# A change to a kernel

A Trainium2 kernel in raw Bass. Each change is traced through the code before it is run; then its result is given, and at the end why.

## The inputs

From the reference program:

~~~python
kernel_name = 'mk_gnn_ffn_d1_gnn_r32_990c88'
~~~

The reference program's inputs, by name, type and shape:

~~~text
x: float32 [3125, 256]
src: int32 [50000]
dst: int32 [50000]
L0_gnn_Wq: float32 [256, 256]
L0_gnn_bq: float32 [256]
L0_gnn_Wk: float32 [256, 256]
L0_gnn_bk: float32 [256]
L0_gnn_Wv: float32 [256, 256]
L0_gnn_bv: float32 [256]
L0_gnn_Wo: float32 [256, 256]
L0_gnn_bo: float32 [256]
L0_gnn_W1: float32 [256, 512]
L0_gnn_b1: float32 [512]
L0_gnn_W2: float32 [512, 256]
L0_gnn_b2: float32 [256]
L0_gnn_bn1_g: float32 [256]
L0_gnn_bn1_b: float32 [256]
L0_gnn_bn2_g: float32 [256]
L0_gnn_bn2_b: float32 [256]
L0_ffn_router_w1: float32 [256, 128]
L0_ffn_router_b1: float32 [128]
L0_ffn_router_w2: float32 [128, 6]
L0_ffn_router_b2: float32 [6]
L0_ffn_expert_w1: float32 [6, 256, 256]
L0_ffn_expert_b1: float32 [6, 256]
L0_ffn_expert_w2: float32 [6, 256, 256]
L0_ffn_expert_b2: float32 [6, 256]
L0_ffn_expert_w3: float32 [6, 256, 256]
L0_ffn_expert_b3: float32 [6, 256]
~~~

## The kernel

This version passes the check below. Parts that the changes do not touch are left out, as marked.

~~~python
from contextlib import ExitStack
import concourse.bass as bass
from concourse import mybir
F32 = mybir.dt.float32
BF16 = mybir.dt.bfloat16
I32 = mybir.dt.int32
ALU = mybir.AluOpType
ACT = mybir.ActivationFunctionType
X = mybir.AxisListType.X
P = 128
N = 3125
D = 256
DC = D // P
HEADS = 8
HD = D // HEADS
E = 50000
NT = -(-N // P)
NTAIL = N - (NT - 1) * P
ET = -(-E // P)
ETAIL = E - (ET - 1) * P
SB = 16
BATCHES = -(-(ET + NT - 1) // SB)
STEPS = BATCHES * SB
TC = 98
TCH = -(-ET // TC)
TB = 4
ROW = D + HEADS
HOME = ROW + HEADS
AGG = HOME
G = 4
NG = SB // G
PARTS = 3
RING = 3
BANKS = 3
BIG = 1e30
FAR = 65536.0
EPS = 1e-5
NEG_SLOPE = 0.2
NC = 448
NCH = -(-N // NC)
NCT = N - (NCH - 1) * NC
FF = 512
FC = FF // P
NEXP = 6
RH = 128
S = 2 * P
ETILES = (2 * N + NEXP * (S - 1)) // S
SLOTC = ETILES * S // P
EMAX = -(-N // S)
WEXP = 2 * DC * D + 2 * DC
def bcast(ap, shape):
    return ap.to_broadcast(shape)
def in_pairs(eng, n, body, peel=1):
    for j in range(min(2 * peel, n)):
        body(j, j % 2)
    if n // 2 > peel:
        with eng.Fori(peel, n // 2) as i:
            body(i * 2, 0)
            body(i * 2 + 1, 1)
    if n % 2 and n > 2 * peel:
        body(n - 1, 0)
class Alloc:
    def __init__(self, nc, ctx, phase):
        self.nc, self.ctx, self.phase = nc, ctx, phase
    def sb(self, name, shape, dt=F32):
        return self.ctx.enter_context(self.nc.sbuf_tensor(f"{self.phase}_{name}", shape, dt))
    def ps(self, name, shape, dt=F32):
        return self.ctx.enter_context(self.nc.psum_tensor(f"{self.phase}_{name}", shape, dt))
    def sem(self, name):
        return self.ctx.enter_context(self.nc.semaphore(f"{self.phase}_{name}"))
def apart(eng, passed):
    eng.sem_inc(passed, 1)
class Chain:
    def __init__(self, eng, sem):
        self.eng, self.sem, self.n = eng, sem, 0
    def link(self, ins):
        self.mark(ins)
        self.join()
    def mark(self, ins):
        ins.then_inc(self.sem, 1)
        self.n = self.n + 1
    def join(self):
        self.eng.wait_ge(self.sem, self.n)
# ... lines 84 to 107 left out
    def _(sp):
        def store_row(j, k):
            sp.wait_ge(row_ready, j + 1)
            sp.dma_start(io["table"][bass.ds(j * P, P), :], qkv[:, k, 2 * D:]).then_inc(row_out[k], 16)
        in_pairs(sp, NT, store_row)
        sp.wait_ge(row_out[0], 16 * ((NT + 1) // 2))
        sp.wait_ge(row_out[1], 16 * (NT // 2))
    @block.gpsimd
    def _(pool):
        def keep_xnT(j, k):
            pool.wait_ge(xnT_ready, j + 1)
            apart(pool, go)
            nc.gpsimd.tensor_copy(xnT[:, :, bass.ds(j * P, P)],
                                  xnT_ring[:, k, :].rearrange("p (c n) -> p c n", c=DC)).then_inc(xnT_kept, 1)
        in_pairs(pool, NT, keep_xnT)
    @block.scalar
    def _(act):
        def normalize(j, k):
            if not isinstance(j, int) or j >= 2:
                act.wait_ge(xnT_done, j - 1)
                apart(act, act_passed)
            row = bass.ds(j, 1)
            nc.scalar.activation(xn[:, k, :], xN[:, row, :].rearrange("p a d -> p (a d)"), ACT.Identity,
                                 bias=offset[:, row], scale=rstd[:, row]).then_inc(xn_ready, 1)
        def evacuate(j, k):
            act.wait_ge(xnT_done, j + 1)
            if not isinstance(j, int) or j >= 2:
                act.wait_ge(xnT_kept, j - 1)
                act.wait_ge(qkv_done, j - 1)
            nc.scalar.copy(xnT_ring[:, k, :], psT[k][:, 0:D]).then_inc(xnT_ready, 1)
        def keep_s(j, k):
            act.wait_ge(row_ready, j + 1)
            apart(act, act_passed)
            nc.scalar.copy(sTab[:, bass.ds(j, 1), :].rearrange("p a h -> p (a h)"), qkv[:, k, 3 * D:]).then_inc(s_kept, 1)
        def step(j, k):
            evacuate(j, k)
            normalize(j + 2, k)
            keep_s(j - 2, k)
# ... lines 146 to 168 left out
        def heads(j, k):
            c.n = base + 2 * j
            dve.wait_ge(qkv_done, j + 1)
            if not isinstance(j, int) or j >= 2:
                dve.wait_ge(row_out[k], (j - k) * 8)
                dve.wait_ge(s_kept, j - 1)
            c.link(nc.vector.tensor_tensor(qkv[:, k, 0:3 * D], psQKV[k][:, 0:3 * D], bias[:], ALU.add))
            c.link(nc.vector.scalar_tensor_tensor(qk[:, k, :], qkv[:, k, 0:D], float(HD) ** -0.5, qkv[:, k, D:2 * D], ALU.mult, ALU.mult))
            nc.vector.tensor_reduce(qkv[:, k, 3 * D:], qk[:, k, :].rearrange("p (h c) -> p h c", h=HEADS), X, ALU.add).then_inc(row_ready, 1)
# ... lines 178 to 180 left out
        def transpose(j, k):
            pe.wait_ge(xn_ready, j + 1)
            if not isinstance(j, int) or j >= 2:
                pe.wait_ge(xnT_ready, j - 1)
            for c in range(DC):
                last = nc.tensor.transpose(psT[k][:, c * P:(c + 1) * P], xn[:, k, c * P:(c + 1) * P], ident[:])
            last.then_inc(xnT_done, 1)
# ... lines 188 to 197 left out
        def step(j, k):
            if not isinstance(j, int) or j + 1 < NT:
                transpose(j + 1, 1 - k)
            product(j, k)
        in_pairs(pe, NT, step)
def plan_steps(nc, a, io, keep, plan, nodes, home):
# ... lines 204 to 257 left out
    LASTP = ET - 1 - (TCH - 1) * TC
# ... lines 259 to 297 left out
    def _(act):
        act.wait_ge(var_ready, 1)
        nc.scalar.activation(xstd[:], xvar[:], ACT.Sqrt).then_inc(std_ready, 1)
# ... lines 301 to 371 left out
        c.mark(nc.vector.tensor_scalar(plan["through"][:], t1[:], -1.0, BIG, ALU.add, ALU.mult))
# ... lines 373 to 390 left out
def load_dense_weights(nc, sp, sem, io, wts):
    for name, key in (("Wo", "wo"), ("W1", "w1"), ("W2", "w2"), ("router_w1", "rw1")):
        sp.dma_start(wts[key][:], io[name].rearrange("(c p) n -> p c n", p=P)).then_inc(sem, 16)
    sp.dma_start(wts["rw2"][:], io["router_w2"]).then_inc(sem, 16)
# ... lines 395 to 402 left out
def run_steps(nc, a, io, keep, plan, home, wts, vself):
    ident, sTab = keep["ident"], keep["sTab"]
    rows = [a.sb(f"rows{i}", [P, SB, AGG]) for i in range(RING)]
    away = a.sb("away", [P, 2, G, P], BF16)
    hot16 = a.sb("hot16", [P, RING, NG, G, P], BF16)
    hotT = a.sb("hotT", [P, 2, G, P], BF16)
    sParts = a.sb("s_parts", [P, NT + 1, PARTS, HEADS], BF16)
# ... lines 410 to 417 left out
    ends = a.sb("ends", [P, 2, SB])
    ahead = [a.sb(f"ahead{i}", [HEADS, SB + 1]) for i in range(RING)]
    behind = a.sb("behind", [HEADS, SB + 1])
    join = a.sb("join_max", [HEADS, 2, SB])
# ... lines 422 to 431 left out
    change = a.sb("change", [1, HEADS])
    ident16 = a.sb("ident16", [P, P], BF16)
    dst = plan["dst"]
    early = vself[:].rearrange("p j d -> p (j d)")
    dstB = early[:, 0:2 * TB * P].rearrange("p (k b s h) -> p k b s h", k=2, b=TB, h=HEADS)
    dstTs, differs = (early[:, n * 2 * TB * P:(n + 1) * 2 * TB * P].rearrange("p (k b e) -> p k b e", k=2, b=TB) for n in (1, 2))
    psHot = [a.ps(f"psHot{i}", [P, G, P], BF16) for i in range(2)]
    psD = a.ps("psD", [P, SB, PARTS * HEADS])
    psHome = [a.ps(f"psHome{i}", [P, 512]) for i in range(BANKS)]
    psJoin = a.ps("psJoin", [P, 512])
    psS = psJoin[:, 0:P]
    psM = psS.rearrange("p (s h) -> p s h", h=HEADS)
    psEnds = psJoin[0:HEADS, 128:128 + 2 * SB].rearrange("p (q s) -> p q s", q=2)
    psOuter = psJoin[:, 192:192 + 2 * SB].rearrange("p (q s) -> p q s", q=2)
    psWas = psJoin[0:1, 256:256 + HEADS]
    psRatio = psJoin[:, 320:320 + HEADS]
    psExp = a.ps("psExp", [P, SB, HEADS])
    psDT = [psHome[i][:].rearrange("p (b e) -> p b e", e=P) for i in range(2)]
    dstB_ready = a.sem("dstB_ready")
    dT_done = a.sem("dT_done")
    dT_copied = a.sem("dT_copied")
    differs_ready = a.sem("differs_ready")
    edge_ready = a.sem("edge_ready")
    gathered = [[a.sem(f"gathered{i}_{g}") for g in range(NG)] for i in range(RING)]
    weights_in = a.sem("weights_in")
    start = a.sem("start")
    away_ready = a.sem("away_ready")
    home_hot_ready = a.sem("home_hot_ready")
    hot_ready = a.sem("hot_ready")
    hotT_done = a.sem("hotT_done")
    hotT_ready = a.sem("hotT_ready")
    sd_done = a.sem("sd_done")
    sd_ready = a.sem("sd_ready")
    ss_ready = a.sem("ss_ready")
    ssT_done = a.sem("ssT_done")
    ssT_ready = a.sem("ssT_ready")
    ends_ready = a.sem("ends_ready")
    ends_done = a.sem("ends_done")
    join_ready = a.sem("join_ready")
    outer_done = a.sem("outer_done")
    runT_ready = a.sem("runT_ready")
    run_done = a.sem("run_done")
    arg_ready = a.sem("arg_ready")
    exp_ready = a.sem("exp_ready")
    was_ready = a.sem("was_ready")
    ratio_ready = a.sem("ratio_ready")
    change_ready = a.sem("change_ready")
    change_done = a.sem("change_done")
    rescaled = a.sem("rescaled")
    msg_ready = a.sem("msg_ready")
    home_done = a.sem("home_done")
    home_added = a.sem("home_added")
    chain = a.sem("dve_chain")
    act_passed = a.sem("act_passed")
    block = a.ctx.enter_context(nc.Block())
    def past(b, first=1):
        return not isinstance(b, int) or b >= first
    def more(b, n):
        return not isinstance(b, int) or b + n < BATCHES
    def in_rounds(eng, body):
        for b in range(BATCHES):
            body(b, b % RING, b // RING)
    def windows(engine, b, g):
        _, w = nc.values_load_multi_w_load_instructions(
            plan["windowI"][0:1, bass.ds(b * SB + g * G, G)], engines=[engine], min_val=0, max_val=NT,
            skip_runtime_bounds_check_because="a step minus its tile is a window")
        return w
    @block.gpsimd
    def _(pool):
        for b in range(BATCHES):
            for s in range(SB):
                if b >= RING and s % G == 0:
                    pool.wait_ge(home_done, (b - RING) * SB + s + G)
                pool.indirect_dma_start(rows[b % RING][:, s, 0:ROW], None, io["table"],
                                        bass.IndirectOffsetOnAxis(plan["srcI"][:, b * SB + s:b * SB + s + 1], 0)).then_inc(gathered[b % RING][s // G], 16)
    @block.sync
    def _(sp):
        load_dense_weights(nc, sp, weights_in, io, wts)
        sp.wait_ge(start, 3)
        sp.dma_start(vself[:], io["table"].rearrange("(j p) n -> p j n", p=P)[:, :, 0:D]).then_inc(weights_in, 16)
        sp.wait_ge(weights_in, 16 * (15 + 2 * NEXP))
    groups = [range(b, min(b + TB, BATCHES)) for b in range(0, BATCHES, TB)]
    def spread_heads(g):
        k, n = g % 2, len(groups[g])
        cols = dst[:, groups[g][0] * SB:(groups[g][-1] + 1) * SB].rearrange("p (b s) -> p b s", s=SB)
        nc.scalar.copy(dstB[:, k, 0:n, :, :], bcast(cols.unsqueeze(3), [P, n, SB, HEADS])).then_inc(dstB_ready, 1)
    def run_edges(act):
        spread_heads(0)
        spread_heads(1)
        for g, members in enumerate(groups):
            k, n = g % 2, len(members)
            act.wait_ge(dT_done, g + 1)
            if g >= 2:
                act.wait_ge(differs_ready, g - 1)
            nc.scalar.copy(dstTs[:, k, 0:n, :], psDT[k][:, 0:n, :]).then_inc(dT_copied, 1)
            if g + 2 < len(groups):
                spread_heads(g + 2)
            act.wait_ge(differs_ready, g + 1)
            nc.scalar.activation(plan["edgeBack"][:, members[0]:members[-1] + 1, P - 1:0:-1], differs[:, k, 0:n, 0:P - 1],
                                 ACT.Copy, scale=-BIG).then_inc(edge_ready, 1)
    @block.scalar
    def _(act):
        def make_hot(x, k, g):
            if past(x, RING):
                act.wait_ge(hotT_done, x * NG - RING * NG + g + 1)
            apart(act, act_passed)
            for s in range(G):
                last = nc.scalar.activation(away[:, g % 2, s, :], plan["iota"][:], ACT.Abs, bias=plan["negRel"][:, bass.ds(x * SB + g * G + s, 1)])
            last.then_inc(away_ready, 1)
            act.wait_ge(away_ready, x * NG + g + 1)
            nc.scalar.activation(hot16[:, k, g, :, :], away[:, g % 2, :, :], ACT.Relu, bias=1.0, scale=-1.0).then_inc(hot_ready, 1)
        def copy_scores(x, k, r):
            for g in range(NG):
                act.wait_ge(gathered[k][g], r * (16 * G) + 16 * G)
            if past(x):
                act.wait_ge(arg_ready, x)
            nc.scalar.copy(ss[:], rows[k][:, :, D:ROW]).then_inc(ss_ready, 1)
        def copy_scores_T(x):
            act.wait_ge(ssT_done, x + 1)
            nc.scalar.copy(ssT[:], psS).then_inc(ssT_ready, 1)
        def copy_hot(x, g):
            act.wait_ge(hotT_done, x * NG + g + 1)
            if past(x) or g >= 2:
                act.wait_ge(sd_done, x * NG + g - 1)
            nc.scalar.copy(hotT[:, g % 2, :, :], psHot[g % 2][:]).then_inc(hotT_ready, 1)
        def exponent(x, k):
            act.wait_ge(was_ready, x + 1)
            nc.scalar.activation(ratio[:], wasr[:], ACT.Exp).then_inc(ratio_ready, 1)
            act.wait_ge(arg_ready, x + 1)
            nc.scalar.activation(psExp[:], ar[:], ACT.Exp).then_inc(exp_ready, 1)
            nc.scalar.activation(rows[k][:, :, D:ROW], ar[:], ACT.Exp).then_inc(exp_ready, 1)
        def home_hot(b, k, g):
            if past(b) or g >= 2:
                act.wait_ge(home_done, b * SB + g * G - G)
            act.wait_ge(hot_ready, b * NG + g + 1)
            nc.scalar.copy(hotHome[:, g % 2, :, :], hot16[:, k, g, :, :]).then_inc(home_hot_ready, 1)
        def batch(b, k, r):
            x, kx = b + 1, (k + 1) % RING
            home_hot(b, k, 1)
            if more(b, 1):
                copy_hot(x, 0)
                copy_hot(x, 1)
            home_hot(b, k, 2)
            if more(b, 1):
                copy_scores(x, kx, r + (k + 1) // RING)
                copy_scores_T(x)
            if more(b, 2):
                make_hot(b + 2, (k + 2) % RING, 0)
            if more(b, 1):
                copy_hot(x, 2)
                copy_hot(x, 3)
            home_hot(b, k, 3)
            if more(b, 2):
                make_hot(b + 2, (k + 2) % RING, 1)
            if more(b, 1):
                exponent(x, kx)
                home_hot(x, kx, 0)
            if more(b, 2):
                make_hot(b + 2, (k + 2) % RING, 2)
                make_hot(b + 2, (k + 2) % RING, 3)
        run_edges(act)
        for g in range(NG):
            make_hot(0, 0, g)
        for g in range(NG):
            copy_hot(0, g)
        copy_scores(0, 0, 0)
        copy_scores_T(0)
        make_hot(1, 1, 0)
        make_hot(1, 1, 1)
        exponent(0, 0)
        home_hot(0, 0, 0)
        make_hot(1, 1, 2)
        make_hot(1, 1, 3)
        in_rounds(act, batch)
    LINKS = 15
    @block.vector
    def _(dve):
        c = Chain(dve, chain)
        nc.vector.tensor_copy(ident16[:], ident[:]).then_inc(start, 1)
        c.link(nc.vector.tensor_copy(sParts[:, :, 0, :], sTab[:]))
        c.link(nc.vector.tensor_tensor(sRest[:], sTab[:], sParts[:, :, 0, :], ALU.subtract))
        c.link(nc.vector.tensor_copy(sParts[:, :, 1, :], sRest[:]))
        c.link(nc.vector.tensor_tensor(sRest[:], sRest[:], sParts[:, :, 1, :], ALU.subtract))
        nc.vector.tensor_copy(sParts[:, :, 2, :], sRest[:]).then_inc(start, 1)
        c.mark(nc.vector.memset(ahead[RING - 1][:, SB:SB + 1], -BIG))
        c.mark(nc.vector.memset(behind[:, SB:SB + 1], -BIG))
        for g, members in enumerate(groups):
            k, n = g % 2, len(members)
            dve.wait_ge(dT_copied, g + 1)
            if g >= 2:
                dve.wait_ge(edge_ready, g - 1)
                c.join()
            nc.vector.tensor_tensor(differs[:, k, 0:n, 0:P - 1], dstTs[:, k, 0:n, 1:P], dstTs[:, k, 0:n, 0:P - 1], ALU.not_equal).then_inc(differs_ready, 1)
            dve.wait_ge(differs_ready, g + 1)
            c.mark(nc.vector.tensor_scalar(plan["edge"][:, members[0]:members[-1] + 1, 1:P], differs[:, k, 0:n, 0:P - 1], -BIG, None, ALU.mult))
        dve.wait_ge(edge_ready, len(groups))
        c.join()
        apart(dve, start)
        base = c.n
        def add_home(b, k, s, w):
            n = b * SB + s
            dve.wait_ge(home_done, n + 1)
            if s:
                dve.wait_ge(home_added, n)
            else:
                dve.wait_ge(rescaled, b * 2 + 2)
            h = home[:, bass.ds(w, 1), :].rearrange("p a d -> p (a d)")
            nc.vector.tensor_tensor(h, h, psHome[(k * SB + s) % BANKS][:, 0:HOME], ALU.add).then_inc(home_added, 1)
        def local_maxima(x):
            c.n = base + x * LINKS
            dve.wait_ge(ssT_ready, x + 1)
            c.link(nc.vector.tensor_tensor_scan(fwd[:], edges_of(x), ssT[:], -BIG, ALU.add, ALU.max))
            c.link(nc.vector.tensor_tensor_scan(local[:, ::-1], back_of(x), fwd[:, ::-1], -BIG, ALU.add, ALU.max))
            nc.vector.tensor_tensor(ends[:], bcast(plan["ofStep"][:].unsqueeze(1), [P, 2, SB]),
                                    bcast(local[:, ::P - 1].unsqueeze(2), [P, 2, SB]), ALU.mult).then_inc(ends_ready, 1)
        def edges_of(x):
            return plan["edge"][:, bass.ds(x, 1), :].rearrange("p a e -> p (a e)")
        def back_of(x):
            return plan["edgeBack"][:, bass.ds(x, 1), :].rearrange("p a e -> p (a e)")
        def join_steps(x, k):
            c.n = base + x * LINKS + 2
            t = bass.ds(x * SB, SB)
            f = ahead[k]
            dve.wait_ge(ends_done, x + 1)
            c.link(nc.vector.tensor_copy(f[:, 0:1], ahead[(k + RING - 1) % RING][:, SB:SB + 1]))
            c.mark(nc.vector.tensor_tensor_scan(f[:, 1:SB + 1], plan["through"][:, t], psEnds[:, 1, :], f[:, 0:1], ALU.add, ALU.max))
            c.link(nc.vector.tensor_tensor_scan(behind[:, SB - 1::-1], plan["throughBack"][:, bass.ds(x, 1), :].rearrange("h a s -> h (a s)"),
                                                psEnds[:, 0, ::-1], -BIG, ALU.add, ALU.max))
            nc.vector.tensor_tensor(join[:, 0, :], f[:, 0:SB], plan["linked"][:, t], ALU.add).then_inc(join_ready, 1)
            nc.vector.tensor_tensor(join[:, 1, :], behind[:, 1:SB + 1], plan["linked"][:, bass.ds(x * SB + 1, SB)], ALU.add).then_inc(join_ready, 1)
        def run_maxima(x):
            c.n = base + x * LINKS + 5
            dve.wait_ge(outer_done, x + 1)
            c.link(nc.vector.tensor_tensor(picked[:], psOuter, bcast(plan["ofStep"][:].unsqueeze(1), [P, 2, SB]), ALU.mult))
            c.link(nc.vector.tensor_reduce(outer[:], picked[:], X, ALU.add))
            c.link(nc.vector.tensor_tensor_scan(fwd[:], edges_of(x), local[:], outer[:, 0:1], ALU.add, ALU.max))
            if past(x):
                dve.wait_ge(run_done, x)
            nc.vector.tensor_tensor_scan(runT[:, ::-1], back_of(x), fwd[:, ::-1], outer[:, 1:2], ALU.add, ALU.max).then_inc(runT_ready, 1)
        def dst_scores(x):
            dve.wait_ge(sd_done, x * NG + NG)
            nc.vector.tensor_reduce(sd[:], psD[:].rearrange("p s (t h) -> p s h t", t=PARTS), X, ALU.add).then_inc(sd_ready, 1)
        def edge_scores(x):
            c.n = base + x * LINKS + 8
            dve.wait_ge(sd_ready, x + 1)
            dve.wait_ge(ss_ready, x + 1)
            if past(x):
                dve.wait_ge(exp_ready, x * 2)
            c.mark(nc.vector.tensor_tensor(at[:], ss[:], sd[:], ALU.add))
            dve.wait_ge(run_done, x + 1)
            c.mark(nc.vector.tensor_tensor(am[:], psM, sd[:], ALU.add))
            c.mark(nc.vector.tensor_tensor(was[:], psWas, sd[0:1, 0, :], ALU.add))
        def leaky_scores(x, k):
            c.n = base + x * LINKS + 11
            c.join()
            c.mark(nc.vector.scalar_tensor_tensor(al[:], at[:], NEG_SLOPE, at[:], ALU.mult, ALU.max))
            c.mark(nc.vector.scalar_tensor_tensor(am[:], am[:], NEG_SLOPE, am[:], ALU.mult, ALU.max))
            c.mark(nc.vector.scalar_tensor_tensor(wasl[:], was[:], NEG_SLOPE, was[:], ALU.mult, ALU.max))
            last = bcast(plan["isLast"][:, bass.ds(x * SB, SB)].unsqueeze(2), [P, SB, HEADS])
            c.mark(nc.vector.tensor_tensor(rows[k][:, :, ROW:AGG], psM, last, ALU.mult))
        def exponents(x):
            c.n = base + x * LINKS + 15
            c.join()
            if past(x):
                dve.wait_ge(ratio_ready, x)
            nc.vector.tensor_tensor(wasr[:], wasl[:], am[0:1, 0, :], ALU.subtract).then_inc(was_ready, 1)
            nc.vector.tensor_tensor(ar[:], al[:], am[:], ALU.subtract).then_inc(arg_ready, 1)
        def messages(b, k, g):
            if g == 0:
                dve.wait_ge(exp_ready, b * 2 + 1)
            v = rows[k][:, g * G:g * G + G, 0:D].rearrange("p s (h c) -> p s h c", h=HEADS)
            ex = bcast(psExp[:, g * G:g * G + G, :].unsqueeze(3), [P, G, HEADS, HD])
            nc.vector.tensor_tensor(v, v, ex, ALU.mult).then_inc(msg_ready, 1)
        def changes(x):
            dve.wait_ge(ratio_ready, x + 1)
            if past(x):
                dve.wait_ge(change_done, x)
            nc.vector.scalar_tensor_tensor(change[:], ratio[:], -1.0, bcast(plan["link"][0:1, bass.ds(x * SB, 1)], [1, HEADS]),
                                           ALU.add, ALU.mult).then_inc(change_ready, 1)
        def rescale(b, w):
            dve.wait_ge(change_done, b + 1)
            if past(b):
                dve.wait_ge(home_added, b * SB)
            h = home[:, bass.ds(w, 1), :].rearrange("p a d -> p (a d)")
            v = h[:, 0:D].rearrange("p (h c) -> p h c", h=HEADS)
            nc.vector.scalar_tensor_tensor(v, bcast(psRatio.unsqueeze(2), [P, HEADS, HD]), 1.0, v, ALU.add, ALU.mult).then_inc(rescaled, 1)
            nc.vector.scalar_tensor_tensor(h[:, D:ROW], psRatio, 1.0, h[:, D:ROW], ALU.add, ALU.mult).then_inc(rescaled, 1)
        def batch(b, k, r):
            x, kx = b + 1, (k + 1) % RING
            w = windows(mybir.EngineType.DVE, b, 0)
            rescale(b, w[0])
            add_home(b, k, 0, w[0])
            messages(b, k, 1)
            add_home(b, k, 1, w[1])
            add_home(b, k, 2, w[2])
            add_home(b, k, 3, w[3])
            if more(b, 1):
                local_maxima(x)
            w = windows(mybir.EngineType.DVE, b, 1)
            add_home(b, k, 4, w[0])
            messages(b, k, 2)
            add_home(b, k, 5, w[1])
            if more(b, 1):
                join_steps(x, kx)
            add_home(b, k, 6, w[2])
            w2 = windows(mybir.EngineType.DVE, b, 2)
            add_home(b, k, 7, w[3])
            if more(b, 1):
                run_maxima(x)
            add_home(b, k, 8, w2[0])
            messages(b, k, 3)
            add_home(b, k, 9, w2[1])
            if more(b, 1):
                dst_scores(x)
            add_home(b, k, 10, w2[2])
            if more(b, 1):
                edge_scores(x)
            add_home(b, k, 11, w2[3])
            if more(b, 1):
                leaky_scores(x, kx)
            w = windows(mybir.EngineType.DVE, b, 3)
            add_home(b, k, 12, w[0])
            if more(b, 1):
                exponents(x)
            add_home(b, k, 13, w[1])
            if more(b, 1):
                changes(x)
                messages(x, kx, 0)
            add_home(b, k, 14, w[2])
            add_home(b, k, 15, w[3])
        local_maxima(0)
        join_steps(0, 0)
        dst_scores(0)
        run_maxima(0)
        edge_scores(0)
        leaky_scores(0, 0)
        exponents(0)
        assert c.n == base + LINKS
        messages(0, 0, 0)
        changes(0)
        in_rounds(dve, batch)
    @block.tensor
    def _(pe):
        def transpose_scores(x):
            pe.wait_ge(ss_ready, x + 1)
            if past(x):
                pe.wait_ge(arg_ready, x)
            nc.tensor.transpose(psS, ss[:].rearrange("p s h -> p (s h)"), ident[:]).then_inc(ssT_done, 1)
        def transpose_hot(x, k, g):
            pe.wait_ge(hot_ready, x * NG + g + 1)
            if past(x) or g >= 2:
                pe.wait_ge(hotT_ready, x * NG + g - 1)
            for s in range(G):
                last = nc.tensor.transpose(psHot[g % 2][:, s, :], hot16[:, k, g, s, :], ident16[:])
            last.then_inc(hotT_done, 1)
        def look_up(x, g):
            w = windows(mybir.EngineType.PE, x, g)
            pe.wait_ge(hotT_ready, x * NG + g + 1)
            if g == 0 and past(x):
                pe.wait_ge(sd_ready, x)
            for s in range(g * G, g * G + G):
                last = nc.tensor.matmul(psD[:, s, :], hotT[:, g % 2, s % G, :],
                                        sParts[:, bass.ds(w[s % G], 1), :, :].rearrange("p a t h -> p (a t h)"), start=True, stop=True)
            last.then_inc(sd_done, 1)
        def step_ends(x):
            pe.wait_ge(ends_ready, x + 1)
            if past(x):
                pe.wait_ge(rescaled, x * 2)
            nc.tensor.matmul(psEnds, plan["ofHead"][:], ends[:], start=True, stop=True).then_inc(ends_done, 1)
        def step_outer(x):
            pe.wait_ge(join_ready, x * 2 + 2)
            nc.tensor.matmul(psOuter, plan["toHead"][:], join[:], start=True, stop=True)
            nc.tensor.matmul(psWas, join[:, 0, 0:1], ident[0:HEADS, 0:HEADS], start=True, stop=True).then_inc(outer_done, 1)
        def transpose_back(x):
            pe.wait_ge(runT_ready, x + 1)
            nc.tensor.transpose(psS, runT[:], ident[:]).then_inc(run_done, 1)
        def spread_change(x):
            pe.wait_ge(change_ready, x + 1)
            pe.wait_ge(home_hot_ready, x * NG + 1)
            nc.tensor.matmul(psRatio, hotHome[0:1, 0, 0, :], change[:], start=True, stop=True).then_inc(change_done, 1)
        def sum_steps(b, k, first, last):
            if first % G == 0:
                pe.wait_ge(exp_ready, b * 2 + 2)
                pe.wait_ge(msg_ready, b * NG + first // G + 1)
                pe.wait_ge(home_hot_ready, b * NG + first // G + 1)
            for s in range(first, last):
                n = b * SB + s
                if past(b) or s >= BANKS:
                    pe.wait_ge(home_added, n + 1 - BANKS)
                nc.tensor.matmul(psHome[(k * SB + s) % BANKS][:, 0:HOME], hotHome[:, s // G % 2, s % G, :], rows[k][:, s, :],
                                 start=True, stop=True).then_inc(home_done, 1)
        def batch(b, k, r):
            x, kx = b + 1, (k + 1) % RING
            if not more(b, 1):
                for g in range(NG):
                    sum_steps(b, k, g * G, g * G + G)
                return
            sum_steps(b, k, 0, 2)
            transpose_hot(x, kx, 0)
            transpose_hot(x, kx, 1)
            sum_steps(b, k, 2, 4)
            transpose_scores(x)
            look_up(x, 0)
            sum_steps(b, k, 4, 6)
            step_ends(x)
            look_up(x, 1)
            sum_steps(b, k, 6, 8)
            step_outer(x)
            transpose_hot(x, kx, 2)
            transpose_hot(x, kx, 3)
            sum_steps(b, k, 8, 9)
            look_up(x, 2)
            look_up(x, 3)
            sum_steps(b, k, 9, 10)
            transpose_back(x)
            sum_steps(b, k, 10, 12)
            sum_steps(b, k, 12, 16)
            spread_change(x)
        pe.wait_ge(start, 2)
        for g, members in enumerate(groups):
            pe.wait_ge(dstB_ready, g + 1)
            if g >= 2:
                pe.wait_ge(dT_copied, g - 1)
            for i in range(len(members)):
                last = nc.tensor.transpose(psDT[g % 2][:, i, :], dstB[:, g % 2, i, :, :].rearrange("p s h -> p (s h)"), ident[:])
            last.then_inc(dT_done, 1)
        pe.wait_ge(dT_copied, len(groups))
        transpose_hot(0, 0, 0)
        transpose_hot(0, 0, 1)
        look_up(0, 0)
        transpose_hot(0, 0, 2)
        look_up(0, 1)
        transpose_hot(0, 0, 3)
        look_up(0, 2)
        look_up(0, 3)
        transpose_scores(0)
        step_ends(0)
        step_outer(0)
        transpose_back(0)
        spread_change(0)
        in_rounds(pe, batch)
MC = 4
W = MC * P
CHUNKS = -(-NT // MC)
LASTT = NT - (CHUNKS - 1) * MC
LASTN = N - (CHUNKS - 1) * W
def in_chunks(eng, body):
    full = CHUNKS - 1
    for m in range(2):
        body(m, m % 2, MC, W)
    with eng.Fori(1, full // 2) as i:
        body(i * 2, 0, MC, W)
        body(i * 2 + 1, 1, MC, W)
    body(full, full % 2, LASTT, LASTN)
def later(m, first):
    return not isinstance(m, int) or m >= first
def merge_attention(nc, a, io, keep, home, vself, wts):
    ident, sTab, xnT = keep["ident"], keep["sTab"], keep["xnT"]
    al = a.sb("alpha", [P, 2, NT, HEADS])
    ex = a.sb("expo", [P, 2, NT, HEADS])
    mx = a.sb("mx", [P, NT, HEADS])
    den = a.sb("den", [P, NT, HEADS])
    attn = a.sb("attn", [P, 2, MC, D])
    selfp = a.sb("selfp", [P, 2, MC, D])
    attnT = a.sb("attnT", [P, 2, DC, W])
    stats = wts["stats1"]
    psT = [[a.ps(f"psAT{k}{i}", [P, 512]) for i in range(2)] for k in range(2)]
    psO = [[a.ps(f"psO{k}{i}", [P, 512]) for i in range(2)] for k in range(2)]
    chain = a.sem("chain")
    arg_ready = a.sem("arg_ready")
    exp_ready = a.sem("exp_ready")
    scales_ready = a.sem("scales_ready")
    self_ready = a.sem("self_ready")
    attn_ready = a.sem("attn_ready")
    aT_done = a.sem("aT_done")
    aT_ready = a.sem("aT_ready")
    proj_done = a.sem("proj_done")
    resid_done = a.sem("resid_done")
    block = a.ctx.enter_context(nc.Block())
    chunks = [(m, m % 2, min(MC, NT - m * MC)) for m in range(CHUNKS)]
    heads = lambda v: v.rearrange("p j (h c) -> p j h c", h=HEADS)
    @block.gpsimd
    def _(pool):
        pool.wait_ge(scales_ready, 1)
        for m, k, tiles in chunks:
            if m >= 2:
                pool.wait_ge(attn_ready, m - 1)
            t = slice(m * MC, m * MC + tiles)
            nc.gpsimd.tensor_tensor(heads(selfp[:, k, 0:tiles, :]), heads(vself[:, t, :]),
                                    bcast(ex[:, 1, t, :].unsqueeze(3), [P, tiles, HEADS, HD]), ALU.mult).then_inc(self_ready, 1)
    @block.scalar
    def _(act):
        act.wait_ge(arg_ready, 1)
        nc.scalar.activation(ex[:], al[:], ACT.Exp).then_inc(exp_ready, 1)
        for m, k, tiles in chunks:
            for c in range(DC):
                act.wait_ge(aT_done, m * DC + c + 1)
                if m >= 2 and c == 0:
                    act.wait_ge(proj_done, (m - 1) * DC)
                nc.scalar.copy(attnT[:, k, c, 0:tiles * P], psT[k][c][:, 0:tiles * P]).then_inc(aT_ready, 1)
    @block.tensor
    def _(pe):
        def transpose(m, k, tiles):
            pe.wait_ge(attn_ready, m + 1)
            for c in range(DC):
                if m >= 2:
                    pe.wait_ge(aT_ready, (m - 2) * DC + c + 1)
                for j in range(tiles):
                    last = nc.tensor.transpose(psT[k][c][:, j * P:(j + 1) * P], attn[:, k, j, c * P:(c + 1) * P], ident[:])
                last.then_inc(aT_done, 1)
        def project(m, k, tiles):
            pe.wait_ge(aT_ready, m * DC + DC)
            for o in range(DC):
                if m >= 2:
                    pe.wait_ge(resid_done, (m - 2) * DC + o + 1)
                for c in range(DC):
                    last = nc.tensor.matmul(psO[k][o][:, 0:tiles * P], wts["wo"][:, c, o * P:(o + 1) * P],
                                            attnT[:, k, c, 0:tiles * P], start=(c == 0), stop=(c == DC - 1))
                last.then_inc(proj_done, 1)
        transpose(*chunks[0])
        for m in range(CHUNKS):
            if m + 1 < CHUNKS:
                transpose(*chunks[m + 1])
            project(*chunks[m])
    @block.vector
    def _(dve):
        c = Chain(dve, chain)
        c.mark(nc.vector.tensor_scalar(al[:, 0], home[:, 0:NT, D:ROW], 0.5, -BIG, ALU.is_lt, ALU.mult))
        c.mark(nc.vector.tensor_tensor(al[:, 1], sTab[:, 0:NT, :], sTab[:, 0:NT, :], ALU.add))
        c.mark(nc.vector.tensor_tensor(den[:], home[:, 0:NT, ROW:HOME], sTab[:, 0:NT, :], ALU.add))
        c.join()
        c.link(nc.vector.tensor_tensor(al[:, 0], al[:, 0], den[:], ALU.add))
        c.link(nc.vector.scalar_tensor_tensor(al[:], al[:], NEG_SLOPE, al[:], ALU.mult, ALU.max))
        c.link(nc.vector.tensor_tensor(mx[:], al[:, 0], al[:, 1], ALU.max))
        nc.vector.tensor_tensor(al[:], al[:], bcast(mx[:].unsqueeze(1), [P, 2, NT, HEADS]), ALU.subtract).then_inc(arg_ready, 1)
        dve.wait_ge(exp_ready, 1)
        c.link(nc.vector.tensor_tensor(den[:], home[:, 0:NT, D:ROW], ex[:, 0], ALU.mult))
        c.link(nc.vector.tensor_tensor(den[:], den[:], ex[:, 1], ALU.add))
        c.link(nc.vector.reciprocal(mx[:], den[:]))
        nc.vector.tensor_tensor(ex[:], ex[:], bcast(mx[:].unsqueeze(1), [P, 2, NT, HEADS]), ALU.mult).then_inc(scales_ready, 1)
        dve.wait_ge(scales_ready, 1)
        def combine(m, k, tiles):
            t = slice(m * MC, m * MC + tiles)
            if m >= 2:
                dve.wait_ge(aT_done, (m - 1) * DC)
            out = attn[:, k, 0:tiles, :]
            c.link(nc.vector.tensor_tensor(heads(out), heads(home[:, t, 0:D]), bcast(ex[:, 0, t, :].unsqueeze(3), [P, tiles, HEADS, HD]), ALU.mult))
            dve.wait_ge(self_ready, m + 1)
            nc.vector.tensor_tensor(out, out, selfp[:, k, 0:tiles, :], ALU.add).then_inc(attn_ready, 1)
        def residual(m, k, tiles):
            for o in range(DC):
                dve.wait_ge(proj_done, m * DC + o + 1)
                h = xnT[:, o, m * W:m * W + tiles * P]
                nc.vector.scalar_tensor_tensor(h, psO[k][o][:, 0:tiles * P], wts["bo"][:, o:o + 1], h, ALU.add, ALU.add).then_inc(resid_done, 1)
            nodes = min(W, N - m * W)
            for o in range(DC):
                dve.wait_ge(resid_done, m * DC + o + 1)
                nc.vector.bn_stats(stats[:, o, m, :], xnT[:, o, m * W:m * W + nodes])
        combine(*chunks[0])
        combine(*chunks[1])
        for m in range(CHUNKS):
            if m + 2 < CHUNKS:
                combine(*chunks[m + 2])
            residual(*chunks[m])
def batch_norm_scale(nc, c, dve, act_sems, stats, norm, gain, shift):
    var_ready, std_ready = act_sems
    for o in range(DC):
        c.mark(nc.vector.bn_aggr(norm["mv"][:, o, :], stats[:, o, :, :]))
    c.join()
    nc.vector.tensor_scalar(norm["var"][:], norm["mv"][:, :, 1], EPS, None, ALU.add).then_inc(var_ready, 1)
    dve.wait_ge(std_ready, 1)
    c.link(nc.vector.reciprocal(norm["var"][:], norm["std"][:]))
    c.link(nc.vector.tensor_tensor(norm["scale"][:], norm["var"][:], gain, ALU.mult))
    c.link(nc.vector.tensor_tensor(norm["var"][:], norm["mv"][:, :, 0], norm["scale"][:], ALU.mult))
    c.link(nc.vector.tensor_tensor(norm["shift"][:], shift, norm["var"][:], ALU.subtract))
def feed_forward(nc, a, io, keep, wts):
# ... lines 1008 to 1038 left out
    def _(pool):
        nc.gpsimd.memset(wts["xN"][:, NT - 1, :], 0.0).then_inc(tail_zero, 1)
# ... lines 1041 to 1044 left out
        def relu(m, k, tiles, nodes):
            for f in range(FC):
                act.wait_ge(ff_done, m * FC + f + 1)
                if later(m, 2) and f == 0:
                    act.wait_ge(y_done, m * DC - DC)
                nc.scalar.activation(hidden[:, k, f, 0:nodes], psF[f][:, 0:nodes], ACT.Relu,
                                     bias=wts["b1"][:, f:f + 1]).then_inc(relu_done, 1)
        in_chunks(act, relu)
    @block.tensor
    def _(pe):
        def up(m, k, tiles, nodes):
            pe.wait_ge(h_ready, m + 1)
            for f in range(FC):
                if later(m, 1):
                    pe.wait_ge(relu_done, m * FC + f + 1 - FC)
                for c in range(DC):
                    last = nc.tensor.matmul(psF[f][:, 0:nodes], wts["w1"][:, c, f * P:(f + 1) * P],
                                            xnT[:, c, bass.ds(m * W, nodes)], start=(c == 0), stop=(c == DC - 1))
                last.then_inc(ff_done, 1)
        def down(m, k, tiles, nodes):
            for o in range(DC):
                if later(m, 2):
                    pe.wait_ge(y_added, m * DC + o + 1 - 2 * DC)
                for f in range(FC):
                    if o == 0:
                        pe.wait_ge(relu_done, m * FC + f + 1)
                    last = nc.tensor.matmul(psY[2 * k + o][:, 0:nodes], wts["w2"][:, f, o * P:(o + 1) * P],
                                            hidden[:, k, f, 0:nodes], start=(f == 0), stop=(f == FC - 1))
                last.then_inc(y_done, 1)
        def chunk(m, k, tiles, nodes):
            up(m, k, tiles, nodes)
            down(m, k, tiles, nodes)
# ... lines 1077 to 1081 left out
        def normalize(m, k, tiles, nodes):
            for o in range(DC):
                h = xnT[:, o, bass.ds(m * W, nodes)]
                last = nc.vector.tensor_scalar(h, h, norm["scale"][:, o:o + 1], norm["shift"][:, o:o + 1], ALU.mult, ALU.add)
            last.then_inc(h_ready, 1)
        in_chunks(dve, normalize)
        def add(m, k, tiles, nodes):
            for o in range(DC):
                dve.wait_ge(y_done, m * DC + o + 1)
                h = xnT[:, o, bass.ds(m * W, nodes)]
                nc.vector.scalar_tensor_tensor(h, psY[2 * k + o][:, 0:nodes], wts["b2"][:, o:o + 1], h, ALU.add, ALU.add).then_inc(y_added, 1)
                dve.wait_ge(y_added, m * DC + o + 1)
                apart(dve, passed)
                last = nc.vector.bn_stats(wts["stats2"][:, o, bass.ds(m, 1), :].rearrange("p a s -> p (a s)"), h)
        in_chunks(dve, add)
def route_nodes(nc, a, io, keep, wts, routed):
# ... lines 1098 to 1156 left out
    before = a.sb("before", [P, P], BF16)
# ... lines 1158 to 1186 left out
    HOTG = 10
    @block.sync
    def _(sp):
        for m, k, tiles in chunks:
            sp.wait_ge(x2_ready, m + 1)
            sp.dma_start(io["x2"][m * W:m * W + tiles * P, :].rearrange("(j p) d -> p j d", p=P), x2[:, k, 0:tiles, :]).then_inc(x2_out[k], 16)
        sp.wait_ge(x2_out[0], 16 * ((CHUNKS + 1) // 2))
        sp.wait_ge(x2_out[1], 16 * (CHUNKS // 2))
# ... lines 1195 to 1212 left out
        def shift_y(m, k, tiles):
            if m >= 2:
                act.wait_ge(yT_done, m - 1)
            for o in range(DC):
                last = nc.scalar.activation(y[:, k, o, 0:tiles * P], xnT[:, o, m * W:m * W + tiles * P], ACT.Identity,
                                            bias=norm["shift"][:, o:o + 1], scale=norm["scale"][:, o:o + 1])
            last.then_inc(y_ready, 1)
        def ln_std(m, k, tiles):
            act.wait_ge(var_ready, m + 2)
            t = slice(m * MC, m * MC + tiles)
            nc.scalar.activation(sdv[:, t], va[:, t], ACT.Sqrt).then_inc(std_ready, 1)
        def copy_x2T(m, k, tiles):
            for c in range(DC):
                act.wait_ge(x2T_done, m * DC + c + 1)
                if m >= 2 and c == 0:
                    act.wait_ge(r_done, m - 1)
                nc.scalar.copy(x2T[:, k, c, 0:tiles * P], psX[c][:, 0:tiles * P]).then_inc(x2T_ready, 1)
        def router_relu(m, k, tiles):
            act.wait_ge(r_done, m + 1)
            if m >= 2:
                act.wait_ge(l_done, m - 1)
            nc.scalar.activation(rh[:, k, 0:tiles * P], psR[:, 0:tiles * P], ACT.Relu, bias=wts["rb1"][:, 0:1]).then_inc(r_relu, 1)
# ... lines 1235 to 1248 left out
        def transpose_y(m, k, tiles):
            pe.wait_ge(y_ready, m + 1)
            if m >= 2:
                pe.wait_ge(x1_ready, m)
            for j in range(tiles):
                for c in range(DC):
                    last = nc.tensor.transpose(psY[k][j // 2][:, (j % 2) * D + c * P:(j % 2) * D + (c + 1) * P], y[:, k, c, j * P:(j + 1) * P], ident[:])
            last.then_inc(yT_done, 1)
        def transpose_x2(m, k, tiles):
            pe.wait_ge(x2_ready, m + 1)
            for c in range(DC):
                if m >= 1:
                    pe.wait_ge(x2T_ready, (m - 1) * DC + c + 1)
                for j in range(tiles):
                    last = nc.tensor.transpose(psX[c][:, j * P:(j + 1) * P], x2[:, k, j, c * P:(c + 1) * P], ident[:])
                last.then_inc(x2T_done, 1)
        def router(m, k, tiles):
            pe.wait_ge(x2T_ready, m * DC + DC)
            if m >= 1:
                pe.wait_ge(r_relu, m)
            for c in range(DC):
                last = nc.tensor.matmul(psR[:, 0:tiles * P], wts["rw1"][:, c, :], x2T[:, k, c, 0:tiles * P], start=(c == 0), stop=(c == DC - 1))
            last.then_inc(r_done, 1)
        def logits(m, k, tiles):
            pe.wait_ge(r_relu, m + 1)
            for j in range(tiles):
                t = m * MC + j
                last = nc.tensor.matmul(psL[:, t * 8:t * 8 + NEXP], rh[:, k, j * P:(j + 1) * P], wts["rw2"][:], start=True, stop=True)
            last.then_inc(l_done, 1)
# ... lines 1278 to 1414 left out
def run_experts(nc, a, io, keep, wts, routed):
# ... lines 1416 to 1418 left out
    GRING = 3
# ... lines 1420 to 1446 left out
    def expert(engine, i):
        _, e = nc.values_load_multi_w_load_instructions(
            expertI[0:1, i:i + 1], engines=[engine], min_val=0, max_val=NEXP - 1,
            skip_runtime_bounds_check_because="the smaller of a count of experts and the last expert")
        return e[0]
# ... lines 1452 to 1471 left out
        def gather(i):
            if i >= GRING:
                pool.wait_ge(xT_done, i - GRING + 1)
            for b in range(2):
                col = 2 * i + b
                pool.indirect_dma_start(xg[:, i % GRING, b, :], None, io["x2"],
                                        bass.IndirectOffsetOnAxis(gatherI[:, col:col + 1], 0)).then_inc(gathered[i % GRING], 16)
        def scatter(i):
            for b in range(2):
                col = 2 * i + b
                pool.wait_ge(zo_ready, col + 1)
                pool.indirect_dma_start(io["mixed"], bass.IndirectOffsetOnAxis(scatterI[:, col:col + 1], 0),
                                        zo[:, i % 2, b, :], None).then_inc(zo_out[i % 2], 16)
# ... lines 1485 to 1494 left out
        def keep_T(i):
            act.wait_ge(xT_done, i + 1)
            if i >= 2:
                act.wait_ge(up_done, 2 * (i - 1))
            nc.scalar.copy(xgT[:, i % 2, :, :].rearrange("p c s -> p (c s)"), psT[i % 2][:]).then_inc(xT_ready, 1)
# ... lines 1500 to 1515 left out
    def _(dve):
        c = Chain(dve, chain)
        def weights(i):
            e = expert(mybir.EngineType.DVE, i)
            if i >= 2:
                dve.wait_ge(mid_done, 2 * (i - 1))
                dve.wait_ge(mid_relu, 2 * (i - 1))
            nc.vector.tensor_copy(wbuf[:, i % 2, :], ew12[:, bass.ds(e, 1), :].rearrange("p a n -> p (a n)")).then_inc(w_ready, 1)
            return e
        def rows_out(i, e):
            if i >= 2:
                dve.wait_ge(zo_out[i % 2], 32 * (i // 2))
            for b in range(2):
                dve.wait_ge(e_done, 2 * i + b + 1)
                nc.vector.tensor_tensor(zo[:, i % 2, b, :], psE[b][:, 0:D],
                                        eb3[:, bass.ds(e, 1), :].rearrange("p a n -> p (a n)"), ALU.add).then_inc(zo_ready, 1)
# ... lines 1532 to 1549 left out
    def _(pe):
        def transpose(i):
            pe.wait_ge(gathered[i % GRING], 32 * (i // GRING + 1))
            if i >= 2:
                pe.wait_ge(xT_ready, i - 1)
            for c in range(DC):
                for b in range(2):
                    last = nc.tensor.transpose(psT[i % 2][:, c * S + b * P:c * S + (b + 1) * P], xg[:, i % GRING, b, c * P:(c + 1) * P], ident[:])
            last.then_inc(xT_done, 1)
# ... lines 1559 to 1573 left out
        def rows(i):
            e = expert(mybir.EngineType.PE, i)
            pe.wait_ge(mid_relu, 2 * i + 2)
            for b in range(2):
# ... lines 1578 to 1592 left out
def build(nc, io):
    with ExitStack() as ctx:
        a = Alloc(nc, ctx, "all")
        io["table"] = nc.dram_tensor("node_table", [NT * P, ROW], F32, kind="Internal").ap()
        io["x2"] = nc.dram_tensor("x2_rows", [NT * P, D], F32, kind="Internal").ap()
        io["mixed"] = nc.dram_tensor("expert_rows", [(2 * NT + SLOTC) * P, D], F32, kind="Internal").ap()
        keep = dict(xnT=a.sb("xnT", [P, DC, NT * P]), sTab=a.sb("sTab", [P, NT + 1, HEADS]), ident=a.sb("ident", [P, P]))
        wts = dict(wo=a.sb("wo", [P, DC, D]), w1=a.sb("w1", [P, DC, FF]), w2=a.sb("w2", [P, FC, D]),
                   rw1=a.sb("rw1", [P, DC, RH]), rw2=a.sb("rw2", [RH, NEXP]), rb1=a.sb("rb1", [RH, 1]),
                   rb2=a.sb("rb2", [P, NEXP]), eb1=a.sb("eb1", [P, NEXP, DC]), eb2=a.sb("eb2", [P, NEXP, DC]),
# ... lines 1603 to 1614 left out
                            through=b.sb("through", [HEADS, STEPS]), throughBack=b.sb("throughBack", [HEADS, BATCHES, SB]),
# ... lines 1616 to 1642 left out
_GNN = ["Wq", "bq", "Wk", "bk", "Wv", "bv", "Wo", "bo", "W1", "b1", "W2", "b2", "bn1_g", "bn1_b", "bn2_g", "bn2_b"]
_FFN = ["router_w1", "router_b1", "router_w2", "router_b2", "expert_w1", "expert_b1", "expert_w2", "expert_b2",
        "expert_w3", "expert_b3"]
_INS = {"x": "x", "src": "src", "dst": "dst"} | {f"L0_gnn_{n}": n for n in _GNN} | {f"L0_ffn_{n}": n for n in _FFN}
def kernel(**inputs):
    import numpy as _np
    import concourse.bacc as _bacc
    from concourse import mybir as _mybir
    from concourse.bass_utils import run_bass_kernel_spmd as _run
    nc = _bacc.Bacc("TRN2", target_bir_lowering=False, num_devices=1)
    arrays, io = {}, {}
    for name, short in _INS.items():
        a = _np.ascontiguousarray(inputs[name])
        arrays[f"in_{name}_dram"] = a
        io[short] = nc.dram_tensor(f"in_{name}_dram", a.shape, _mybir.dt.from_np(a.dtype), kind="ExternalInput").ap()
    io["out"] = nc.dram_tensor("out_0_dram", (N, D), _mybir.dt.float32, kind="ExternalOutput").ap()
# ... lines 1659 to 1662 left out
~~~

## The check

Each version is built for the chip and then run in the instruction-level simulator with its race detector on. The run must end, and the outputs must be finite and agree with the reference within bounds. A version can fail by a data race, a semaphore race, a deadlock, NaN or inf, wrong values, a read of memory that it has not written, or a refusal by the build. The simulator fills memory that was never written with NaN and refuses most reads of bytes that still belong to an earlier tile.

## Change 1, to the kernel above

~~~diff
--- before.py
+++ after.py
@@ -569,25 +569,24 @@
             x, kx = b + 1, (k + 1) % RING
             home_hot(b, k, 1)
             if more(b, 1):
+                copy_scores(x, kx, r + (k + 1) // RING)
                 copy_hot(x, 0)
                 copy_hot(x, 1)
+                copy_scores_T(x)
             home_hot(b, k, 2)
-            if more(b, 1):
-                copy_scores(x, kx, r + (k + 1) // RING)
-                copy_scores_T(x)
             if more(b, 2):
                 make_hot(b + 2, (k + 2) % RING, 0)
+                make_hot(b + 2, (k + 2) % RING, 1)
             if more(b, 1):
                 copy_hot(x, 2)
                 copy_hot(x, 3)
             home_hot(b, k, 3)
             if more(b, 2):
-                make_hot(b + 2, (k + 2) % RING, 1)
+                make_hot(b + 2, (k + 2) % RING, 2)
             if more(b, 1):
+                home_hot(x, kx, 0)
                 exponent(x, kx)
-                home_hot(x, kx, 0)
             if more(b, 2):
-                make_hot(b + 2, (k + 2) % RING, 2)
                 make_hot(b + 2, (k + 2) % RING, 3)
         run_edges(act)
         for g in range(NG):
@@ -718,47 +717,48 @@
             nc.vector.scalar_tensor_tensor(h[:, D:ROW], psRatio, 1.0, h[:, D:ROW], ALU.add, ALU.mult).then_inc(rescaled, 1)
         def batch(b, k, r):
             x, kx = b + 1, (k + 1) % RING
-            w = windows(mybir.EngineType.DVE, b, 0)
-            rescale(b, w[0])
-            add_home(b, k, 0, w[0])
+            w0 = windows(mybir.EngineType.DVE, b, 0)
+            rescale(b, w0[0])
+            add_home(b, k, 0, w0[0])
             messages(b, k, 1)
-            add_home(b, k, 1, w[1])
-            add_home(b, k, 2, w[2])
-            add_home(b, k, 3, w[3])
+            add_home(b, k, 1, w0[1])
+            add_home(b, k, 2, w0[2])
             if more(b, 1):
                 local_maxima(x)
-            w = windows(mybir.EngineType.DVE, b, 1)
-            add_home(b, k, 4, w[0])
+            w1 = windows(mybir.EngineType.DVE, b, 1)
+            add_home(b, k, 3, w0[3])
             messages(b, k, 2)
-            add_home(b, k, 5, w[1])
+            add_home(b, k, 4, w1[0])
             if more(b, 1):
                 join_steps(x, kx)
-            add_home(b, k, 6, w[2])
-            w2 = windows(mybir.EngineType.DVE, b, 2)
-            add_home(b, k, 7, w[3])
+            add_home(b, k, 5, w1[1])
+            add_home(b, k, 6, w1[2])
             if more(b, 1):
                 run_maxima(x)
+            w2 = windows(mybir.EngineType.DVE, b, 2)
+            add_home(b, k, 7, w1[3])
+            messages(b, k, 3)
             add_home(b, k, 8, w2[0])
-            messages(b, k, 3)
+            if more(b, 1):
+                dst_scores(x)
             add_home(b, k, 9, w2[1])
             if more(b, 1):
-                dst_scores(x)
+                edge_scores(x)
             add_home(b, k, 10, w2[2])
             if more(b, 1):
-                edge_scores(x)
+                leaky_scores(x, kx)
+            w3 = windows(mybir.EngineType.DVE, b, 3)
             add_home(b, k, 11, w2[3])
             if more(b, 1):
-                leaky_scores(x, kx)
-            w = windows(mybir.EngineType.DVE, b, 3)
-            add_home(b, k, 12, w[0])
-            if more(b, 1):
                 exponents(x)
-            add_home(b, k, 13, w[1])
+            add_home(b, k, 12, w3[0])
             if more(b, 1):
                 changes(x)
+            add_home(b, k, 13, w3[1])
+            if more(b, 1):
                 messages(x, kx, 0)
-            add_home(b, k, 14, w[2])
-            add_home(b, k, 15, w[3])
+            add_home(b, k, 14, w3[2])
+            add_home(b, k, 15, w3[3])
         local_maxima(0)
         join_steps(0, 0)
         dst_scores(0)
@@ -776,6 +776,7 @@
             pe.wait_ge(ss_ready, x + 1)
             if past(x):
                 pe.wait_ge(arg_ready, x)
+                pe.wait_ge(rescaled, x * 2)
             nc.tensor.transpose(psS, ss[:].rearrange("p s h -> p (s h)"), ident[:]).then_inc(ssT_done, 1)
         def transpose_hot(x, k, g):
             pe.wait_ge(hot_ready, x * NG + g + 1)
@@ -784,8 +785,7 @@
             for s in range(G):
                 last = nc.tensor.transpose(psHot[g % 2][:, s, :], hot16[:, k, g, s, :], ident16[:])
             last.then_inc(hotT_done, 1)
-        def look_up(x, g):
-            w = windows(mybir.EngineType.PE, x, g)
+        def look_up(x, g, w):
             pe.wait_ge(hotT_ready, x * NG + g + 1)
             if g == 0 and past(x):
                 pe.wait_ge(sd_ready, x)
@@ -829,23 +829,24 @@
             sum_steps(b, k, 0, 2)
             transpose_hot(x, kx, 0)
             transpose_hot(x, kx, 1)
+            transpose_scores(x)
+            w0, w1 = (windows(mybir.EngineType.PE, x, g) for g in (0, 1))
             sum_steps(b, k, 2, 4)
-            transpose_scores(x)
-            look_up(x, 0)
+            look_up(x, 0, w0)
             sum_steps(b, k, 4, 6)
             step_ends(x)
-            look_up(x, 1)
+            look_up(x, 1, w1)
+            w2, w3 = (windows(mybir.EngineType.PE, x, g) for g in (2, 3))
             sum_steps(b, k, 6, 8)
             step_outer(x)
             transpose_hot(x, kx, 2)
             transpose_hot(x, kx, 3)
             sum_steps(b, k, 8, 9)
-            look_up(x, 2)
-            look_up(x, 3)
+            look_up(x, 2, w2)
+            look_up(x, 3, w3)
             sum_steps(b, k, 9, 10)
             transpose_back(x)
-            sum_steps(b, k, 10, 12)
-            sum_steps(b, k, 12, 16)
+            sum_steps(b, k, 10, 16)
             spread_change(x)
         pe.wait_ge(start, 2)
         for g, members in enumerate(groups):
@@ -858,12 +859,12 @@
         pe.wait_ge(dT_copied, len(groups))
         transpose_hot(0, 0, 0)
         transpose_hot(0, 0, 1)
-        look_up(0, 0)
+        look_up(0, 0, windows(mybir.EngineType.PE, 0, 0))
         transpose_hot(0, 0, 2)
-        look_up(0, 1)
+        look_up(0, 1, windows(mybir.EngineType.PE, 0, 1))
         transpose_hot(0, 0, 3)
-        look_up(0, 2)
-        look_up(0, 3)
+        look_up(0, 2, windows(mybir.EngineType.PE, 0, 2))
+        look_up(0, 3, windows(mybir.EngineType.PE, 0, 3))
         transpose_scores(0)
         step_ends(0)
         step_outer(0)
~~~

### Trace

1. Hunks in the diff's order.
 - ACT `batch`: `copy_scores(x)` moves before `copy_hot(x, 0)`, and `copy_scores_T(x)` follows `copy_hot(x, 1)`. `make_hot(b + 2, 1)` and `make_hot(b + 2, 2)` move earlier. `home_hot(x, kx, 0)` precedes `exponent`. Touches ss, ssT, hot16, hotHome, psExp.
 - DVE `batch`: window loads get names w0 to w3. `local_maxima`, `messages`, `run_maxima` and the score stages move relative to the sixteen `add_home` calls.
 - PE `transpose_scores`: adds `pe.wait_ge(rescaled, x * 2)`; the bank is psJoin.
 - PE `look_up`: takes w as an argument.
 - PE `batch`: `transpose_scores(x)` moves before `sum_steps(b, k, 2, 4)`. Window loads are hoisted. `sum_steps(b, k, 10, 12)` and `sum_steps(b, k, 12, 16)` become `sum_steps(b, k, 10, 16)`.
 - PE prologue: windows are passed explicitly.

2. ss and gathers on ACT. `copy_scores(x)` waits `gathered[k][g]` and `arg_ready, x`. For x=1 the gathers into rows[1] have no reuse wait. For x=3, Pool waits home_done for batch 0, which is finished when ACT is in batch 2. ss(x-1) is read by `at` on DVE, joined before arg_ready x, and by the PE transpose, which precedes ssT and therefore arg_ready. The write is ordered.

3. psJoin with the earlier transpose. Could PE write psS while DVE reads psRatio in `rescale(b)`? Both lie in one 2 KiB bank, so an overlap would collide. For b=0, x=1 the new wait is rescaled >= 2, and `rescale(0)` makes exactly two increments. `rescale(b)` needs change_done b+1, from `spread_change(b)` in the previous PE round or the prologue, so the wait can be met. Reads of psM and psWas belong to x-1 and are joined in `exponents` before arg_ready x. `step_ends(x)` comes later and needs ends_ready, hence ssT_ready, so ACT's psS read is over. `step_outer` needs join_ready, after psEnds was read and linked. The bank holds.

4. Deadlock from `home_hot(x, kx, 0)` before `exponent`. It waits home_done >= 16b+12. PE step 11 needs home_added >= 16b+9, that is `add_home` of step 8. DVE reaches that with no need for exponent(x): before it stand `run_maxima` (outer_done, given after PE steps 6 and 7) and `messages(b, k, 3)`. `changes(x)` waits ratio_ready x+1 only after `add_home` 12, whose matmul needs home_added 16b+10. No cycle there.

5. Earlier DVE places. `local_maxima(x)` follows `add_home` 2 and needs ssT_ready. ACT gets there after copy_hot(x,0) and (x,1), whose transposes precede `transpose_scores` on PE; PE reached them after steps 0 and 1. `join_steps` follows `add_home` 4: PE step 5 needs home_added 3 and then step_ends runs. `run_maxima` follows `add_home` 6: PE step 7 needs home_added 5, then step_outer. `dst_scores` follows `add_home` 8: PE runs step 8, then look_up 2 and 3. `edge_scores` follows `add_home` 9: PE runs step 9, then transpose_back, with runT_ready already given. All progress. The chain offsets (0, 2, 5, 8, 11, 15) keep their order, and no linked stage changes its place among the links.

6. Window registers. On PE w0 and w1 are live together, then w1 briefly, then w2 and w3: eight values. DVE holds five at most, which the earlier code also did with w and w2. The indices match each step: step 3 uses w0[3], step 4 w1[0], step 7 w1[3], step 8 w2[0], step 11 w2[3], step 12 w3[0].

7. The merged `sum_steps(b, k, 10, 16)`. The guard is `if first % G == 0:` and it holds three waits: exp_ready 2b+2, `msg_ready, b * NG + first // G + 1` and `home_hot_ready, b * NG + first // G + 1`. Formerly first=12 gave 12 % 4 = 0, so PE waited for msg_ready 4b+4 and home_hot_ready 4b+4. Now first=10 gives 10 % 4 = 2, so neither wait is emitted. Calls with first 0, 4 and 8 still wait for groups 0, 1 and 2. Group 3 has no wait in any round with more(b, 1). Are the two producers ordered another way?

8. Messages of group 3. `messages(b, k, 3)` writes rows[k][:, 12:16, 0:D] and is issued before `add_home` 8. PE step 12 (b=0, n=12) waits home_added >= 10, which comes from `add_home` 9, later on the same VectorE queue. The skill's vector page calls that queue strict FIFO but warns that the drain is no data-visibility fence. This part may hold through the later increment; the verdict need not rest on it.

9. hotHome of group 3. ACT's `home_hot(b, k, 3)` writes `hotHome[:, g % 2, :, :]`, slot 1, and increments home_hot_ready to 4b+4. PE steps 12 to 15 read `hotHome[:, s // G % 2, s % G, :]`, also slot 1. PE's last wait on ACT before them is `hotT_ready, x * NG + 4` in look_up(x, 3), from copy_hot(x, 3). ACT issues `home_hot(b, k, 3)` after copy_hot(x, 3), so that wait does not cover it.

10. Indirect paths through DVE. Steps 12, 13, 14 and 15 wait home_added 16b+10, +11, +12 and +13. Ahead of those adds DVE waits on sd_done, run_done, ss_ready x+1, exp_ready 2x, outer_done, and in `exponents` ratio_ready x. The ACT products among them are copy_scores(x) and the exponent of batch b, each issued before `home_hot(b, k, 3)`. `transpose_back` waits only runT_ready, whose chain starts from ssT_ready, also earlier. No path reaches home_hot_ready 4b+4. For b=0, PE may read slot 1 while it still holds group 1's one-hots, or while ACT writes group 3's.

11. The reverse side: `home_hot(b, k, 3)` waits home_done >= 16b+8, which orders it after steps 4 to 7 but says nothing of steps 12 to 15. A middle round such as b=10 has the same gap at n=172, with home_added 170 as the only wait. Only the last round escapes, since it calls `sum_steps(b, k, g * G, g * G + G)` with first=12. `spread_change(x)` does wait on home_hot_ready x*NG+1, but after step 15, too late.

12. Remaining places. `make_hot(b+2, g)` overwrites slot (k+2)%3, whose last home_hot readers on ACT are covered by the home_done wait in `home_hot(b, k, 2)`, and waits on hotT_done for PE. exponent(x) writes psExp after was_ready x+1, which follows `messages(b, k, 3)` in DVE order. Neither outranks step 9.

13. Weighing. The merge removes the only edge between ACT's write of hotHome slot 1 for group 3 and PE's reads of it, from round 0 on. No schedule supplies that edge, so a race detector should report it even if timing happens to give correct values. Stale one-hots would give wrong sums, but only on some timings. No deadlock, semaphore race or build refusal was found ahead of it. The forecast is a data race between `home_hot(b, k, 3)` and the matmuls of steps 12 to 15.

Verdict before the run: it fails with a data race (chance of passing: 4 in 100).

### Result

The version failed with a data race.

~~~text
RaceCondition: Single-core race (core 0)
READ(steps_hotHome) without proper synchronization with prior op WRITE(steps_hotHome) which is Activation instruction #166, but this READ is only synchronized with Activation instructions through #165.
Prior Instruction I-2159 : ACT TensorCopy wait:S[steps_hot_ready]>=4 out=[dt.float32@steps_hotHome_set+512:[[1024, 128], [1, 512]]] in=[dt.bfloat16@steps_hot16_set+1536:[[6144, 128], [1, 512]]]  update:S[steps_home_hot_ready]++1
Current Instruction I-10527 :  PE Matmult wait:S[steps_home_added]>=10 out=[dt.float32@steps_psHome0_set:[[512, 128], [1, 272]]] in=[dt.float32@steps_rows0_set+3264:[[4352, 128], [1, 272]], dt.float32@steps_hotHome_set+512:[[1024, 128], [1, 128]]] start_tensor_calc=True stop_tensor_calc=True tile_size=(128, 128) tile_position=(0, 0)  update:S[steps_home_done]++1
~~~

## Trying a fix

Steps 7 and 9 found it: I-2159, ACT's write at `steps_hotHome_set+512`, is #166, while step 12's matmul I-10527, holding only `home_added` >= 10, is ordered through #165. A call starting at 12 restores both group 3 waits, which starting at 10 skips.

~~~diff
--- before.py
+++ after.py
@@ -847,5 +847,6 @@
             sum_steps(b, k, 9, 10)
             transpose_back(x)
-            sum_steps(b, k, 10, 16)
+            sum_steps(b, k, 10, 12)
+            sum_steps(b, k, 12, 16)
             spread_change(x)
         pe.wait_ge(start, 2)
~~~

The call with first=12 waits for `home_hot_ready` 4b+4 and `msg_ready` 4b+4, covering steps 12 to 15. ACT reaches `home_hot(b, k, 3)` on `home_done` 16b+8 and look-ups that PE has already issued, so no cycle appears. The matmul order and space are unchanged. The remaining risk is a fault in the moved stages that the early race hid; the walked orders of `psJoin`, `hotHome` and the score buffers hold, so a pass is likely. Chance of passing: 94 in 100.

The patched version passed the check.

The run confirms that the split clears the race and that no other fault then shows in the simulator; the patched version was not run on a chip. The patch cures the fault and gives up only the merge of the two calls. No second place needs mending: the other calls enter their groups at 0, 4 and 8. The moved stages passed together, and no run tested one alone.

## Why change 1 failed

The rule is the code's own guard, `if first % G == 0:`: a call to `sum_steps` waits only for the group that its first step opens. Before the change, the separate call from step 12 protected group 3. Of its three waits, exp_ready repeats a count already met at first=0; home_hot_ready is the one this race needed.

A chip is exposed too. The Trainium skill's architecture page says engines run in parallel and meet only through semaphores, and calls unsynchronised access to the same memory a real hazard. Stale group 1 one-hots or a half-written slot would send messages to wrong rows, when timing allows (not run).

The trace in hindsight. The forecast was right, and by the real cause. Step 7 decided it; steps 9 and 10 showed that no other path covers the write.

One attribution in step 8 is wrong: the vector page carries the warning about the drain, but the words strict FIFO for VectorE's queue stand on the tensor and PSUM pages.

Step 8 left open whether the msg_ready loss alone is a fault; no run settles it, since the patched version restores that wait as well. The pass settles the deadlock and psJoin doubts of steps 3 to 6 for the simulator only.

To carry over. When calls to a helper that emits waits only under a condition on its first argument are merged or split, evaluate that condition for each new call and list the waits that vanish. Here two adjacent ranges that look equivalent to one lose the waits of the group that starts inside.
